# Two top-2 mixture-of-experts passes around a gated state-space layer

A Trainium2 kernel in raw Bass, and a series of changes to it. Each change is traced through the code, then its result is given.

The kernel normalises 4096 rows in eight chunks of 512, routes each row to two of eight experts, runs a gated state-space block on the result, and then routes and runs the experts a second time. The router builds one-hot tables on DVE and PE sums them in PSUM, from which DVE forms the slot indices `idx_i`. An expert pass walks 71 tiles of 128 slots: Pool gathers rows through the four `xg` buffers, PE forms the projections in PSUM, DVE and ACT take them from there, and Pool adds the scaled rows in `yb` into `x1_dram` or `out` by accumulating scatters. SP first fills `x1_dram` with `x` and stages the low parts of `w2` through `w2_lo_dram`. Semaphores order the engines: `xg_in` and `xg_tr` for the gathers, `ye_done` and `ye_ready` for the outputs, and `added`, which lets one scatter follow another.

## The inputs

The reference program's inputs, by name, type and shape:

~~~text
L0_attn_T: float32 [1, 4096, 256]
L0_attn_norm_scale: float32 [256]
L0_attn_in_w: float32 [512, 256]
L0_attn_in_b: float32 [512]
L0_attn_dw_w: float32 [256, 1, 3]
L0_attn_dw_b: float32 [256]
L0_attn_pw_w: float32 [256, 256]
L0_attn_pw_b: float32 [256]
L0_attn_f_win: float32 [64, 256]
L0_attn_f_wout: float32 [256, 64]
L0_attn_f_logA: float32 [64]
L0_attn_f_B: float32 [64]
L0_attn_f_C: float32 [64]
L0_attn_f_logdt: float32 []
L0_attn_b_win: float32 [64, 256]
L0_attn_b_wout: float32 [256, 64]
L0_attn_b_logA: float32 [64]
L0_attn_b_B: float32 [64]
L0_attn_b_C: float32 [64]
L0_attn_b_logdt: float32 []
L0_attn_out_w: float32 [256, 256]
L0_attn_out_b: float32 [256]
L0_ffn_Wg: float32 [256, 8]
L0_ffn_W11: float32 [8, 256, 512]
L0_ffn_W12: float32 [8, 256, 512]
L0_ffn_W2: float32 [8, 512, 256]
~~~

## The kernel

This version passes the check below. Parts that the changes do not touch are left out, as marked.

~~~python
from contextlib import ExitStack
import concourse.bass as bass
from concourse import mybir
F32 = mybir.dt.float32
F32R = mybir.dt.float32r
I32 = mybir.dt.int32
U32 = mybir.dt.uint32
BF16 = mybir.dt.bfloat16
ALU = mybir.AluOpType
ACT = mybir.ActivationFunctionType
AX = mybir.AxisListType
P = 128
L, D = 4096, 256
E, I, TOPK = 8, 512, 2
N = 64
DC, IC = D // P, I // P
NT = L // P
G = 4
CH = G * P
NCH = NT // G
ET = L * TOPK // P + E - 1
NQ = NT * TOPK
QB = 16
NQB = NQ // QB
ROWS = L + P
XG = 4
LN_EPS, RMS_EPS, SUM_EPS, A_EPS = 1e-5, 1e-6, 1e-8, 1e-6
C_NS, C_INB, C_DWW, C_DWB, C_PWB, C_LOGA, C_B, C_C, C_LOGDT = 0, 2, 6, 12, 14, 16, 17, 18, 19
NCOLS = 20
def build(nc, x, wg, w11, w12, w2, in_x, in_gate, pw, wint, woutt, out_wt, out_b, cols, out):
    ctx = ExitStack()
    with ctx:
        def sb(name, shape, dt=F32):
            return ctx.enter_context(nc.sbuf_tensor(name, shape, dt))
        def sem(name):
            return ctx.enter_context(nc.semaphore(name))
        xn_dram = nc.dram_tensor("xn_rows", [ROWS, D], F32, kind="Internal").ap()
        x1_dram = nc.dram_tensor("x1_rows", [ROWS, D], F32, kind="Internal").ap()
        gates_dram = nc.dram_tensor("gate_rows", [P * NT, E], F32, kind="Internal").ap()
        w11_lo_dram = nc.dram_tensor("w11_lo_rows", [P, E * DC * I], F32, kind="Internal").ap()
        w12_lo_dram = nc.dram_tensor("w12_lo_rows", [P, E * DC * I], F32, kind="Internal").ap()
        w2_lo_dram = nc.dram_tensor("w2_lo_rows", [P, E * IC * D], F32, kind="Internal").ap()
        w11_hi = sb("w11_hi", [P, E * DC, I], F32R)
        w12_hi = sb("w12_hi", [P, E * DC, I], F32R)
        with nc.sbuf_tensor("x_all", [P, NT, D], F32) as x_all:
# ... lines 46 to 66 left out
        ABAR, BBAR, UB, EXPA, DT, AA, ADT, DEN, RDEN, FRAC, ONE, UALL = range(12)
        with nc.sbuf_tensor("seq", [P, DC, L + 8], F32) as seq, nc.sbuf_tensor("gate", [P, DC, L], F32) as gate:
# ... lines 69 to 74 left out
        with nc.sbuf_tensor("states", [P, 2, CH], F32) as states:
# ... lines 76 to 78 left out
        with nc.sbuf_tensor("work", [P, 7168], F32) as work:
# ... lines 80 to 102 left out
        fence, table = sb("fence", [P, 1]), sb("table", [P, 1])
        def part(at, *shape):
            n = 1
            for s in shape:
                n *= s
            v = work[:, at:at + n]
            if len(shape) == 2:
                v = v.rearrange("p (a b) -> p a b", b=shape[1])
            if len(shape) == 3:
                v = v.rearrange("p (a b c) -> p a b c", b=shape[1], c=shape[2])
            return v
        xin = [part(b * 1024, G, D) for b in range(2)]
# ... lines 115 to 117 left out
        W = CH + 2
        xt1_hi = [lo2_place[:, b * DC * W:(b + 1) * DC * W].rearrange("p (c l) -> p c l", l=W) for b in range(2)]
        half1 = lo_place[:, L + 8:2 * (L + 8)]
        xt1_lo = [half1[:, at:at + DC * W].rearrange("p (c l) -> p c l", l=W) for at in (2048, 2048 + DC * W)]
        m_hi, m_lo = (half1[:, at:at + 3 * DC * P].rearrange("p (k c n) -> p k c n", k=3, c=DC) for at in (0, 3 * DC * P))
        gate_hi = ft_hi[1].rearrange("p c k -> p (c k)").rearrange("p (c n) -> p c n", c=DC)
        gate_lo = half1[:, 6 * DC * P:6 * DC * P + DC * D].rearrange("p (c n) -> p c n", c=DC)
        tap_w = seq[:, 1, 2048:2048 + 3 * DC * P].rearrange("p (k c n) -> p k c n", k=3, c=DC)
        t_rows, x2 = ([seq[:, 1, at + b * 1024:at + (b + 1) * 1024].rearrange("p (t d) -> p t d", d=D) for b in range(2)] for at in (0, 2048))
        def part16(at, *shape):
            n = 1
            for k in shape:
                n *= k
            v = work[:, at:at + n // 2].bitcast(BF16)
            if len(shape) == 2:
                v = v.rearrange("p (a b) -> p a b", b=shape[1])
            if len(shape) == 3:
                v = v.rearrange("p (a b c) -> p a b c", b=shape[1], c=shape[2])
            return v
        place_row = part16(0, P, QB)
        vals = part(1024, NT, E)
        top_e = part(1280, NT, E).bitcast(U32)
        onehot = part16(1536, TOPK, E, NT)
        chosen = part16(1792, E * NT)
        upto = part16(1920, E * NT)
        slot, shifted = part(1920, NQ), part(1920 + NQ, NQ)
        tile_q, place_q = part16(2048, NQ), part16(2080, NQ)
        small = part(2112, 48)
        sums = part(2304, 4 * NT)
        at_e = part(2160, E * NT)
        picked = part(2416, TOPK, NT, E)
        pair_tile = [part16(at, 2, ET, QB) for at in (5344, 2160)]
        pair_place = [part16(at, P, QB) for at in (3296, 4320)]
        tile_row = part16(6480, ET, QB)
        behind, ones = part16(6144, P), part16(6208, P)
        seg = part16(6272, E, NT)
        past_end, past_ends = part(1024, ET, E - 1), part(1024 + ET * (E - 1), ET)
        pw_sb = part(6144, DC, D)
        wint_sb = part(6656, DC, P)
        woutt_sb = part(6912, D)
        zeros = states[:, 0, 0:D]
        w2_piece = [a[:, h, :] for a in (in_sb, states) for h in range(2)]
        iota_i = xg[2][:, 0:P].bitcast(I32)
        bank = [ctx.enter_context(nc.psum_tensor(f"bank{k}", [P, 512], F32)) for k in range(8)]
        ps_t = bank[0:2]
        ps_p = bank[2:6]
        ps_l = bank[6]
        ps_u = bank[7]
        ps_x, ps_f = bank[0], bank[1]
# ... lines 167 to 170 left out
        w2_hi_ready, w2_lo_pool, w2_lo_dve, w2_lo_in = sem("w2_hi_ready"), sem("w2_lo_pool"), sem("w2_lo_dve"), sem("w2_lo_in")
        w2_lo_out = [sem(f"w2_lo_out{b}") for b in range(4)]
        tap_ready, m_done, m_step, m_ready, lo_step, xlo_ready = (sem(n) for n in ("tap_ready", "m_done", "m_step", "m_ready", "lo_step", "xlo_ready"))
        pool_const, const_ready = sem("pool_const"), sem("const_ready")
# ... lines 175 to 178 left out
        hi11_ready, hi12_ready, lo11_ready, lo12_ready, lo_out, lo_in, xt_step = (sem(n) for n in ("hi11_ready", "hi12_ready", "lo11_ready", "lo12_ready", "lo_out", "lo_in", "xt_step"))
        x1_out = sem("x1_out")
        x_in = [sem(f"x_in{b}") for b in range(2)]
        x_out = [sem(f"x_out{b}") for b in range(2)]
# ... lines 183 to 198 left out
        def rows(dram, c):
            return dram[bass.ds(c * CH, CH), :].rearrange("(j p) d -> p j d", p=P)
        RS = 33
        GATHERS = [(ET - p + XG - 1) // XG for p in range(XG)]
        W2_PIECES = E * IC // 2
        W2_POOL = W2_PIECES - 4
        @block.sync
        def _(sp):
            def load_x(c, b):
                sp.dma_start(x_all[:, bass.ds(c * G, G), :], rows(x, c)).then_inc(x_in[b], 16)
# ... lines 209 to 221 left out
            def load_w2(q):
                sp.dma_start(w2_raw[:, q * NT // 4:(q + 1) * NT // 4, :], w2[q * E // 4:(q + 1) * E // 4].rearrange("e (c p) d -> p (e c) d", p=P)).then_inc(s_w2[q], 16)
# ... lines 224 to 233 left out
            for k in range(W2_PIECES):
                if k < W2_POOL:
                    sp.wait_ge(w2_lo_pool, k + 1)
                else:
                    sp.wait_ge(w2_lo_dve, k - W2_POOL + 1)
                sp.dma_start(w2_lo_dram[:, k * 2 * D:(k + 1) * 2 * D], w2_piece[k % 4]).then_inc(w2_lo_out[k % 4], 16)
                if k == 3:
                    load_w2(3)
            sp.dma_start(x1_dram[0:L, :].rearrange("(p t) d -> p (t d)", p=P), x.rearrange("(p t) d -> p (t d)", p=P)).then_inc(x1_out, 16)
            for b in range(4):
                sp.wait_ge(w2_lo_out[b], 16 * (W2_PIECES // 4))
            sp.dma_start(inx_sb, in_x.rearrange("(c p) n -> p c n", p=P)).then_inc(s_attw, 16)
            sp.dma_start(ing_sb, in_gate.rearrange("(c p) n -> p c n", p=P)).then_inc(s_attw, 16)
            sp.dma_start(outw_sb[:], out_wt.rearrange("(c p) n -> p c n", p=P)).then_inc(s_attw, 16)
            sp.dma_start(outb_sb[:], out_b.to_broadcast([P, D])).then_inc(s_attw, 16)
            def load_w2_lo(r, e, b):
                n = e * 16 + E * 16 * r
                if not (isinstance(n, int) and n == 0):
                    sp.wait_ge(w2_lo_in, n)
                sp.dma_start(w2_lo[:, b * IC:(b + 1) * IC, :].bitcast(F32).rearrange("p c d -> p (c d)"),
                             w2_lo_dram[:, bass.ds(e * IC * D, IC * D)]).then_inc(w2_lo_in, 16)
            def first_w2_lo(r):
                sp.wait_ge(slots_ready, r + 1)
                for e in range(2):
                    load_w2_lo(r, e, e)
                sp.wait_ge(gates_ready, r + 1)
                sp.dma_start(gates_dram.rearrange("(p t) e -> p (t e)", p=P), logits[:].rearrange("p t e -> p (t e)")).then_inc(gates_out, 16)
# ... lines 261 to 318 left out
        def _(pool):
            step = 0
            def link(ins):
                nonlocal step
                step += 1
                ins.then_inc(pool_const, 1)
                pool.wait_ge(pool_const, step)
            nc.gpsimd.memset(zeros, 0.0)
            nc.gpsimd.memset(neg_half[:], -0.5)
# ... lines 328 to 330 left out
            nc.gpsimd.affine_select(out=ident[:], in_=ident[:], compare_op=ALU.not_equal, fill=1.0, base=0,
                                    pattern=[[-1, P]], channel_multiplier=1)
            nc.gpsimd.iota(e_row[:], pattern=[[1, E]], base=0, channel_multiplier=0, allow_small_or_imprecise_dtypes=True)
            nc.gpsimd.iota(pad_id[:], pattern=[[1, 1]], base=L + 1, channel_multiplier=1, allow_small_or_imprecise_dtypes=True)
            nc.gpsimd.iota(p_plus_1[:], pattern=[[1, 1]], base=1, channel_multiplier=1, allow_small_or_imprecise_dtypes=True)
            nc.gpsimd.iota(tile_of_q[:], pattern=[[1, NT], [0, TOPK]], base=0, channel_multiplier=0,
                           allow_small_or_imprecise_dtypes=True).then_inc(const_ready, 1)
            def rsqrt_ln(k, b):
                pool.wait_ge(mv_ready, k + 1)
                nc.gpsimd.tensor_tensor(vars_[:, b, 0, :], mv[:, b, :, 1], ln_eps[:], ALU.add).then_inc(rstd_step, 1)
                pool.wait_ge(rstd_step, k + 1)
                nc.gpsimd.tensor_tensor(rstd[:, b, 0, :], vars_[:, b, 0, :], neg_half[:], ALU.pow).then_inc(rstd_ready, 1)
            def rsqrt_rms(i, b):
                k = i + NCH
                pool.wait_ge(mv_ready, k + 1)
                nc.gpsimd.tensor_copy(x1_mean[:, bass.ds(i * G, G)], mv[:, b, :, 0])
                nc.gpsimd.tensor_tensor(vars_[:, b, 0, :], mv[:, b, :, 1], ln_eps[:], ALU.add).then_inc(kept, 1)
                nc.gpsimd.tensor_scalar(vars_[:, b, 1, :], mv[:, b, :, 1], 1.0 + RMS_EPS, LN_EPS * RMS_EPS, ALU.mult, ALU.add).then_inc(rstd_step, 1)
                pool.wait_ge(rstd_step, k + 1)
                nc.gpsimd.tensor_tensor(rstd[:, b, 1, :], vars_[:, b, 1, :], neg_half[:], ALU.pow).then_inc(rstd_ready, 1)
                pool.wait_ge(kept, i * 2 + 1)
                nc.gpsimd.tensor_tensor(x1_rstd[:, bass.ds(i * G, G)], vars_[:, b, 0, :], neg_half[:], ALU.pow).then_inc(kept, 1)
            def residual(i, m, b):
                pool.wait_ge(t_ready, i + 1)
                if not isinstance(m, int):
                    pool.wait_ge(x_out[b], m * 16)
                    pool.wait_ge(norm_ready, i + (2 * NCH - 1))
                nc.gpsimd.tensor_tensor(x2[b], xin[b], t_rows[b], ALU.add).then_inc(res_step, 1)
                pool.wait_ge(res_step, i + 1)
                nc.gpsimd.tensor_tensor(x2[b], x2[b], outb_sb[:].unsqueeze(1).to_broadcast([P, G, D]), ALU.add).then_inc(res_ready, 1)
            def route_consts(r):
                if r == 0:
                    pool.wait_ge(wct_ready, 1)
                else:
                    pool.wait_ge(o_done, NCH)
                nc.gpsimd.memset(ones, 1.0)
                nc.gpsimd.memset(behind, -1.0)
                link(nc.gpsimd.memset(seg, 1.0))
                nc.gpsimd.memset(seg[:, :, 0], 0.0)
                nc.gpsimd.affine_select(out=behind, in_=behind, compare_op=ALU.is_ge, fill=0.0, base=0,
                                        pattern=[[-1, P]], channel_multiplier=1).then_inc(route_const, 1)
                nc.gpsimd.iota(place_row, pattern=[[-1, P], [0, QB]], base=0, channel_multiplier=0, allow_small_or_imprecise_dtypes=True)
                nc.gpsimd.iota(tile_row, pattern=[[1, ET], [0, QB]], base=0, channel_multiplier=0,
                               allow_small_or_imprecise_dtypes=True).then_inc(route_const, 1)
            def experts(r):
                base = r * ET
                def gather(t):
                    if t >= XG:
                        pool.wait_ge(xg_tr, t + (base + 1 - XG))
                    nc.gpsimd.indirect_dma_start(xg[t % XG], None, xn_dram,
                                                 bass.IndirectOffsetOnAxis(ap=idx_i[:, t:t + 1], axis=0)).then_inc(xg_in[t % XG], 16)
                def gather_gates(t):
                    nc.gpsimd.indirect_dma_start(gates_in[:, t % XG * E:(t % XG + 1) * E], None, gates_dram,
                                                 bass.IndirectOffsetOnAxis(ap=idx_g[:, t:t + 1], axis=0)).then_inc(gates_here[t % XG], 16)
                def scatter(t):
                    pool.wait_ge(ye_ready, t + (base + 1))
                    if t + base > 0:
                        pool.wait_ge(added, 16 * (t + base))
                    nc.gpsimd.indirect_dma_start(x1_dram if r == 0 else out, bass.IndirectOffsetOnAxis(ap=idx_i[:, t:t + 1], axis=0), yb[t % 2], None,
                                                 compute_op=ALU.add).then_inc(added, 16)
                pool.wait_ge(slots_ready, r + 1)
                for b in range(2):
                    pool.wait_ge(xn_out[b], 16 * (NCH // 2) * (r + 1))
                pool.wait_ge(pads_out, 48)
                if r == 0:
                    pool.wait_ge(x1_out, 16)
                else:
                    for b in range(2):
                        pool.wait_ge(x_out[b], 16 * (NCH // 2))
                for t in range(XG):
                    gather(t)
                pool.wait_ge(gates_out, 16 * (r + 1))
                for t in range(XG):
                    gather_gates(t)
                for t in range(ET):
                    if t + XG < ET:
                        gather(t + XG)
                    if t >= 3:
                        scatter(t - 3)
                        if t + 1 >= XG and t + 1 < ET:
                            gather_gates(t + 1)
                for t in range(ET - 3, ET):
                    scatter(t)
            def low_part(e):
                k = slice(e * DC, (e + 1) * DC)
                pool.wait_ge(hi12_ready, e + 1)
                nc.gpsimd.tensor_tensor(w12_lo[:, k, :], w12_raw[:, k, :], w12_hi[:, k, :].bitcast(F32), ALU.subtract).then_inc(lo12_ready, 1)
            def low_w2(k):
                pool.wait_ge(w2_hi_ready, k + 1)
                nc.gpsimd.tensor_tensor(w2_piece[k % 4], w2_piece[k % 4], w2_hi[:, 2 * k:2 * k + 2, :].bitcast(F32).rearrange("p c d -> p (c d)"),
                                        ALU.subtract).then_inc(w2_lo_pool, 1)
            for k in range(NCH):
                rsqrt_ln(k, k % 2)
                if k >= 4:
# ... lines 425 to 434 left out
            experts(0)
            with pool.Fori(0, NCH // 2) as j:
                for b in range(2):
                    rsqrt_rms(j * 2 + b, b)
            pool.wait_ge(s_attw, 64)
            for b in range(2):
                residual(b, 0, b)
            with pool.Fori(0, NCH // 2 - 1) as j:
                for b in range(2):
                    rsqrt_ln(j * 2 + (b + 2 * NCH), b)
# ... lines 445 to 450 left out
        def _(act):
# ... lines 452 to 457 left out
            def rows_t(k, b):
                act.wait_ge(tr_done, k + 1)
                for h in range(DC):
                    last = nc.scalar.activation(xnt[b][:, h, :], ps_t[h][:], ACT.Copy)
                last.then_inc(xnt_ready, 1)
            def logits_out(n, c):
                act.wait_ge(logits_done, n + 1)
                nc.scalar.activation(logits[:, bass.ds(c * G, G), :].rearrange("p t e -> p (t e)"), ps_l[:, 0:G * E], ACT.Copy).then_inc(logits_copied, 1)
            def load_table(function):
                nc.scalar.activation(table[:], ssm[:, ONE:ONE + 1], function)
            def split_w2(pieces):
                for k in pieces:
# ... lines 470 to 473 left out
                    else:
                        act.wait_ge(w2_lo_out[b], m * 16)
                    split_w2_piece(k, b)
            def split_w2_piece(k, b):
                rows_k = w2_raw[:, 2 * k:2 * k + 2, :].rearrange("p c d -> p (c d)")
                nc.scalar.activation(w2_piece[b], rows_k, ACT.Copy)
                nc.scalar.activation(w2_hi[:, 2 * k:2 * k + 2, :].rearrange("p c d -> p (c d)"), rows_k, ACT.Copy).then_inc(w2_hi_ready, 1)
# ... lines 481 to 487 left out
            def experts(r):
                base = r * ET
                def hidden_high(t, p):
                    act.wait_ge(f_tr, t + (base + 1))
                    if not (isinstance(t, int) and t < 2):
                        act.wait_ge(ye_done, t + base)
                    nc.scalar.activation(ft_hi[p].rearrange("p c k -> p (c k)"), ps_f[:], ACT.Copy).then_inc(ft_hi_ready, 1)
                def output(t, h, q):
                    act.wait_ge(ye_done, t + (base + 2))
                    act.wait_ge(gates_here[q], (h + (r * GATHERS[q] + 1)) * 16)
                    if not (isinstance(t, int) and t < 2):
                        act.wait_ge(added, t * 16 + 16 * (base - 1))
                    both = act.value_load(eid[0:1, bass.ds(t + 2, 1)], min_val=0, max_val=E * E - 1)
                    e = (both >> (E - 1).bit_length()).with_bounds(min_val=0, max_val=E - 1)
                    nc.scalar.activation(yb[q % 2], ps_u[:, 0:D], ACT.Copy, scale=gates_in[:, bass.ds(e + q * E, 1)]).then_inc(ye_ready, 1)
                def tile(t, h, q):
                    p = q % 2
                    early = t if isinstance(t, int) else ET
                    act.wait_ge(g_done, t + (base + 1))
                    if early > 1:
                        act.wait_ge(f_step, t + (base - 1))
                    nc.scalar.activation(sg[p], ps_g[p][:], ACT.Sigmoid).then_inc(sg_ready, 1)
                    if early > 0:
                        hidden_high(t - 1, 1 - p)
                    if early > 1:
                        output(t - 2, h + (q - 2) // XG, (q - 2) % XG)
                act.wait_ge(slots_ready, r + 1)
                act.wait_ge(tiles_ready, r + 1)
                for t in range(XG):
                    tile(t, t // XG, t % XG)
                with act.Fori(0, ET // XG - 1) as h:
                    for q in range(XG):
                        tile(h * XG + (q + XG), h + 1, q)
                for t in range(ET // XG * XG, ET):
                    tile(t, t // XG, t % XG)
                hidden_high(ET - 1, (ET - 1) % 2)
                for t in range(ET - 2, ET):
                    output(t, t // XG, t % XG)
            def load_w11(e, b):
                k = bass.ds(e * DC, DC)
                act.dma_start(w11_raw[:, k, :], w11[bass.ds(e, 1)].rearrange("e (c p) i -> p (e c) i", p=P)).then_inc(w11_in[b], 16)
            def high_w11(e, m, b):
                k = bass.ds(e * DC, DC)
                act.wait_ge(w11_in[b], m * 16 + 16)
                nc.scalar.activation(w11_hi[:, k, :], w11_raw[:, k, :], ACT.Copy).then_inc(hi11_ready, 1)
            def high_w12(e, m, b):
                k = bass.ds(e * DC, DC)
                act.wait_ge(w12_in[b], m * 16 + 16)
                nc.scalar.activation(w12_hi[:, k, :], w12_raw[:, k, :], ACT.Copy).then_inc(hi12_ready, 1)
            def rows_out(k, b):
                act.wait_ge(norm_ready, k + 1)
                act.dma_start(rows(xn_dram, k), xn[b]).then_inc(xn_out[b], 16)
            def chunk(k, m, b):
                rows_out(k, 1 - b)
                rows_t(k, 1 - b)
                high_w11(k - 1, m, b)
                load_w11(k + 1, b)
                logits_out(k - 1, k - 1)
# ... lines 546 to 574 left out
            def gate_out(i):
                for jc in range(DC):
                    act.wait_ge(proj_done, i * DC + (jc + 1))
                    nc.scalar.activation(gate[:, jc, bass.ds(i * CH, CH)], ps_p[2 + jc][:], ACT.Sigmoid,
                                         bias=col[:, C_INB + DC + jc:C_INB + DC + jc + 1]).then_inc(xz_ready, 1)
# ... lines 580 to 587 left out
            def take_states(i, b, c):
                nc.scalar.activation(states[:, b, :], seq[:, 0, bass.ds(c * CH + 1, CH)], ACT.Copy).then_inc(states_in, 1)
# ... lines 590 to 600 left out
            def states_ahead(i, b, c):
                act.wait_ge(y_done, i - 1)
                act.wait_ge(bwd_done, i + 1)
                take_states(i, b, c)
# ... lines 605 to 632 left out
        def _(dve):
            def chain(sem_, start):
                at = [start]
                def link(ins, wait=True):
                    at[0] += 1
                    ins.then_inc(sem_, 1)
                    if wait:
                        dve.wait_ge(sem_, at[0])
                return link, at
            v = lambda k: ssm[:, k:k + 1]
# ... lines 643 to 656 left out
            def rows_of(b):
                return lambda t: xin[b][:, t, :]
            def ln_stats(k, b, src):
                for t in range(G):
# ... lines 661 to 667 left out
            def ln_apply(k, b, src, which=0):
                dve.wait_ge(rstd_ready, k + 1)
                for t in range(G):
                    last = nc.vector.tensor_scalar(xn[b][:, t, :], src(t), mv[:, b, t, 0:1], rstd[:, b, which, t:t + 1], ALU.subtract, ALU.mult)
                last.then_inc(norm_ready, 1)
            def router(r):
                dve.wait_ge(logits_copied, NCH * (r + 1))
                for b in range(2):
                    dve.wait_ge(xn_out[b], 16 * (NCH // 2) * (r + 1))
                    if r == 1:
                        dve.wait_ge(x_out[b], 16 * (NCH // 2))
                link, at = chain(route_step, r * RS)
                lg = logits[:]
                by_k = lambda a: a.rearrange("p t k -> p k t")
                flat = lambda a: a.rearrange("p t e -> p (t e)")
                for t in range(NT):
                    last = nc.vector.max(vals[:, t, :], lg[:, t, :])
# ... lines 685 to 687 left out
                link(last)
                link(nc.vector.tensor_tensor(onehot, by_k(top_e.bitcast(I32)[:, :, 0:TOPK]).unsqueeze(2).to_broadcast([P, TOPK, E, NT]),
                                             e_row[:].unsqueeze(1).unsqueeze(3).to_broadcast([P, TOPK, E, NT]), ALU.is_equal))
                of_k = [onehot[:, k].rearrange("p e t -> p (e t)") for k in range(TOPK)]
                link(nc.vector.tensor_tensor(chosen, of_k[0], of_k[1], ALU.add))
                dve.wait_ge(route_const, 2 * r + 1)
                nc.vector.tensor_tensor_scan(upto, seg.rearrange("p e t -> p (e t)"), chosen, 0.0, ALU.mult, ALU.add).then_inc(counts_ready, 1)
                nc.vector.tensor_tensor(lg, lg, vals[:, :, 0:1].to_broadcast([P, NT, E]), ALU.subtract).then_inc(below_max, 1)
                shift, shifted_sum, tiles, first, ends = (small[:, at_:at_ + E] for at_ in (0, 8, 17, 25, 33))
                one = ssm[:, ONE:ONE + 1].to_broadcast([P, E])
                up_to_tile = float(3 * 2 ** 29)
                link(nc.vector.memset(small[:, 16:17], 0.0))
                dve.wait_ge(ranks_done, r + 1)
                rank_ps, cnt = ps_u[:, 0:NT * E], ps_u[:, NT * E:NT * E + E]
                link(nc.vector.tensor_scalar(shift, cnt, P / 2 - 0.5, up_to_tile, ALU.add, ALU.add))
                link(nc.vector.tensor_scalar(tiles, shift, -up_to_tile, float(P), ALU.add, ALU.max))
                link(nc.vector.tensor_tensor_scan(first, one, small[:, 16:16 + E], 0.0, ALU.mult, ALU.add))
                link(nc.vector.tensor_tensor(at_e.rearrange("p (e t) -> p e t", e=E), rank_ps.rearrange("p (e t) -> p e t", e=E),
                                             first.unsqueeze(2).to_broadcast([P, E, NT]), ALU.add))
                link(nc.vector.tensor_tensor(picked, onehot.rearrange("p k e t -> p k t e"),
                                             at_e.rearrange("p (e t) -> p t e", e=E).unsqueeze(1).to_broadcast([P, TOPK, NT, E]), ALU.mult))
                link(nc.vector.reduce_sum(by_k(slot.rearrange("p (t k) -> p t k", k=TOPK)), picked, AX.X))
                link(nc.vector.tensor_scalar(shifted, slot, 0.5 - P / 2, up_to_tile, ALU.add, ALU.add))
                nc.vector.tensor_scalar(tile_q, shifted, -up_to_tile, 1.0 / P, ALU.add, ALU.mult)
                link(nc.vector.scalar_tensor_tensor(place_q, shifted, -up_to_tile, slot, ALU.add, ALU.subtract))
                dve.wait_ge(route_const, 2 * r + 2)
                for g in range(NQB):
                    b = g % 2
                    q = slice(g * QB, (g + 1) * QB)
                    across = lambda a, n: a[:, q].unsqueeze(1).to_broadcast([P, n, QB])
                    if g >= 2:
                        dve.wait_ge(inv_used, r * (NQB - 1) + g - 1)
                    here, of_tile = pair_tile[b][:, 0], pair_tile[b][:, 1]
                    link(nc.vector.tensor_tensor(here, tile_row, across(tile_q, ET), ALU.is_equal))
                    nc.vector.tensor_tensor(pair_place[b], place_row, across(place_q, P), ALU.is_equal)
                    link(nc.vector.tensor_tensor(of_tile, here, across(tile_of_q[:], ET), ALU.mult))
                    nc.vector.tensor_scalar(here, here, p_plus_1[:], None, ALU.mult).then_inc(oh_ready, 1)
                link(nc.vector.tensor_tensor_scan(ends, one, tiles, 0.0, ALU.mult, ALU.add))
                link(nc.vector.tensor_scalar(ends, ends, 1.0 / P, None, ALU.mult))
                link(nc.vector.tensor_tensor(past_end, tile_row[:, :, 0:1].to_broadcast([P, ET, E - 1]),
                                             ends[:, 0:E - 1].unsqueeze(1).to_broadcast([P, ET, E - 1]), ALU.is_ge))
                dve.wait_ge(inv_done, r + 1)
                inv_p, inv_t = ps_l[:, 0:ET], ps_l[:, ET:2 * ET]
                pad, token = at_e[:, 0:ET], at_e[:, ET:2 * ET]
                nc.vector.tensor_scalar(pad, inv_p, 0.0, pad_id[:], ALU.is_equal, ALU.mult)
                link(nc.vector.tensor_copy(token, inv_t))
                link(nc.vector.scalar_tensor_tensor(token, token, float(P), inv_p, ALU.mult, ALU.add))
                nc.vector.scalar_tensor_tensor(idx_i[:], token, -1.0, pad, ALU.add, ALU.add).then_inc(slots_ready, 1)
                link(nc.vector.reduce_sum(past_ends, past_end, AX.X))
                nc.vector.tensor_copy(tile_ends[:], ends)
# ... lines 738 to 749 left out
                link(nc.vector.reciprocal(share, divisor))
                nc.vector.scalar_tensor_tensor(lg, lg, 0.5, share.unsqueeze(2).to_broadcast([P, NT, E]), ALU.mult, ALU.mult).then_inc(gates_ready, 1)
                if r == 0:
                    for k in range(W2_POOL, W2_PIECES):
                        dve.wait_ge(w2_hi_ready, k + 1)
                        nc.vector.tensor_tensor(w2_piece[k % 4], w2_piece[k % 4], w2_hi[:, 2 * k:2 * k + 2, :].bitcast(F32).rearrange("p c d -> p (c d)"),
                                                ALU.subtract).then_inc(w2_lo_dve, 1)
                dve.wait_ge(slots_ready, r + 1)
                assert at[0] == (r + 1) * RS, at[0] - r * RS
            def experts(r):
                base = r * ET
                def rows_in(t, p):
                    dve.wait_ge(xg_tr, t + (base + 1))
                    hi, lo = (a[p].rearrange("p c k -> p (c k)") for a in (xt_hi, xt_lo))
                    nc.vector.tensor_copy(hi, ps_x[:, 0:D]).then_inc(xt_step, 1)
                    dve.wait_ge(xt_step, t + (base + 1))
                    nc.vector.tensor_tensor(lo, ps_x[:, 0:D], hi.bitcast(F32), ALU.subtract).then_inc(xt_ready, 1)
                def hidden_low(t, p):
                    dve.wait_ge(ft_hi_ready, t + (base + 1))
                    hi, lo = (a[p].rearrange("p c k -> p (c k)") for a in (ft_hi, ft_lo))
                    nc.vector.tensor_tensor(lo, ps_f[:], hi.bitcast(F32), ALU.subtract).then_inc(ft_ready, 1)
                def tile(t, p, first=False, last=False):
                    dve.wait_ge(sg_ready, t + (base + 1))
                    nc.vector.tensor_tensor(sg[p], sg[p], ps_g[p][:], ALU.mult).then_inc(f_step, 1)
                    if not last:
                        rows_in(t + 1, 1 - p)
                    if not first:
                        hidden_low(t - 1, 1 - p)
                    dve.wait_ge(f_step, t + (base + 1))
                    dve.wait_ge(v_done, t + (base + 1))
                    nc.vector.tensor_tensor(fu[p], sg[p], ps_v[p][:], ALU.mult).then_inc(f_ready, 1)
                rows_in(0, 0)
                tile(0, 0, first=True)
                with dve.Fori(0, ET // 2 - 1) as h:
                    tile(h * 2 + 1, 1)
                    tile(h * 2 + 2, 0)
                tile(ET - 2, 1)
                tile(ET - 1, 0, last=True)
                hidden_low(ET - 1, 0)
            def stats_x(k, j, b):
                dve.wait_ge(x_in[b], j * 16 + 16)
                ln_stats(k, b, x_of(k))
            def x_of(k):
                return lambda t: x_all[:, bass.ds(k * G + t, 1), :].rearrange("p a d -> p (a d)")
            def norm_x(k, j, b):
                dve.wait_ge(tr_done, k - 1)
                dve.wait_ge(xn_out[b], j * 16)
                ln_apply(k, b, x_of(k))
            def low_part(e):
                k = bass.ds(e * DC, DC)
                dve.wait_ge(hi11_ready, e + 1)
                nc.vector.tensor_tensor(w11_lo[:, k, :], w11_raw[:, k, :], w11_hi[:, k, :].bitcast(F32), ALU.subtract).then_inc(lo11_ready, 1)
# ... lines 802 to 826 left out
            def stats_x1(i, m, b):
                dve.wait_ge(x_in[b], m * 16 + 16 * (NCH // 2 + 1))
                ln_stats(i + NCH, b, rows_of(b))
            def norm_x1(i, b):
                dve.wait_ge(tr_done, i + (NCH - 1))
                ln_apply(i + NCH, b, rows_of(b), 1)
            def rows_low(i, b, last=False):
# ... lines 834 to 837 left out
                dve.wait_ge(lo_step, i + 1)
                zero = seq[:, 0, 0:DC].unsqueeze(2)
                for a in (xt1_hi, xt1_lo):
                    if isinstance(i, int) and i == 0:
# ... lines 842 to 848 left out
            def take_u(c, b):
                dve.wait_ge(u_done, c + 1)
                nc.vector.tensor_scalar(seq[:, 0, bass.ds(c * CH + 1, CH)], ps_u1[b][:], v(UALL), v(BBAR), ALU.add, ALU.mult).then_inc(u_ready, 1)
            def scan_forward(c):
                here = seq[0:N, 0, bass.ds(c * CH + 1, CH)]
                dve.wait_ge(u_ready, c + 1)
                dve.wait_ge(fwd_done, c + 1)
                nc.vector.tensor_tensor_scan(here, ssm[0:N, ABAR:ABAR + 1].to_broadcast([N, CH]), here,
                                             seq[0:N, 0, bass.ds(c * CH, 1)], ALU.mult, ALU.add).then_inc(fwd_done, 1)
# ... lines 858 to 915 left out
            def gate_y(i, c):
                dve.wait_ge(y_done, i + 1)
                for h in range(DC):
                    last = nc.vector.tensor_tensor(mix[:, h, :], gate[:, h, bass.ds(c * CH, CH)], ps_p[h][:], ALU.mult)
                last.then_inc(yg_ready, 1)
# ... lines 921 to 927 left out
            def stats_x2(i, b):
                dve.wait_ge(x2_ready, i + 1)
                ln_stats(i + 2 * NCH, b, x2_of(b))
            def x2_of(b):
                return lambda t: x2[b][:, t, :]
            def norm_x2(i, m, b):
                dve.wait_ge(tr_done, i + (2 * NCH - 1))
                dve.wait_ge(xn_out[b], m * 16 + 16 * (NCH // 2))
                ln_apply(i + 2 * NCH, b, x2_of(b))
# ... lines 937 to 958 left out
            experts(1)
        @block.tensor
        def _(pe):
            def transposes(k, b):
# ... lines 963 to 965 left out
                for t in range(G):
                    for h in range(DC):
                        last = nc.tensor.transpose(ps_t[h][:, t * P:(t + 1) * P], xn[b][:, t, h * P:(h + 1) * P], ident[:])
                last.then_inc(tr_done, 1)
            def route_chunk(k, n, b):
# ... lines 971 to 973 left out
                for t in range(G):
                    for h in range(DC):
                        last = nc.tensor.matmul(ps_l[:, t * E:(t + 1) * E], xnt[b][:, h, t * P:(t + 1) * P], wg_sb[:, h, :],
                                                start=(h == 0), stop=(h == DC - 1))
                last.then_inc(logits_done, 1)
            def fold():
                pe.wait_ge(s_setw, 48)
                pe.wait_ge(s_cols, 16)
                for dc in range(DC):
                    for ec in range(DC):
                        nc.tensor.matmul(ps_p[0][:, dc * P:(dc + 1) * P], pw_sb[:, ec, dc * P:(dc + 1) * P], wint_sb[:, ec, :],
                                         start=(ec == 0), stop=(ec == DC - 1))
                for ec in range(DC):
                    last = nc.tensor.matmul(ps_p[1][:, 0:1], wint_sb[:, ec, :], col[:, C_PWB + ec:C_PWB + ec + 1], start=(ec == 0), stop=(ec == DC - 1))
                last.then_inc(wct_done, 1)
            def router(r):
                pe.wait_ge(route_const, 2 * r + 1)
                pe.wait_ge(counts_ready, r + 1)
                nc.tensor.matmul(ps_u[:, 0:NT * E], behind, chosen, start=True, stop=False)
                mm = nc.tensor.matmul(ps_u[:, 0:NT * E], ones, upto, start=False, stop=True)
                if r == 0:
                    mm.then_inc(ye_done, 1)
                per_tile = upto.rearrange("p (e t) -> p t e", t=NT)
                nc.tensor.matmul(ps_u[:, NT * E:NT * E + E], ones, per_tile[:, NT - 1, :], start=True, stop=True).then_inc(ranks_done, 1)
                for g in range(NQB):
                    b = g % 2
                    pe.wait_ge(oh_ready, r * NQB + g + 1)
                    for q in range(QB):
                        last = nc.tensor.matmul(ps_l[:, 0:2 * ET], pair_place[b][:, :, q], pair_tile[b][:, :, :, q],
                                                start=(g == 0 and q == 0), stop=(g == NQB - 1 and q == QB - 1))
                    last.then_inc(inv_done if g == NQB - 1 else inv_used, 1)
            def experts(r):
                base = r * ET
                def rows_in(h, p):
                    pe.wait_ge(xg_in[p], (h + (r * GATHERS[p] + 1)) * 16)
                    for c in range(DC):
                        last = nc.tensor.transpose(ps_x[:, c * P:(c + 1) * P], xg[p][:, c * P:(c + 1) * P], ident[:])
                    last.then_inc(xg_tr, 1)
                def up(p, w_hi_sb, w_lo_sb, dst, e, done):
                    for c in range(DC):
                        of = lambda w: w[:, bass.ds(e * DC + c, 1), :].rearrange("p a i -> p (a i)")
                        parts = ((xt_hi, w_hi_sb), (xt_hi, w_lo_sb), (xt_lo, w_hi_sb))
                        for n, (xt, w) in enumerate(parts):
                            last = nc.tensor.matmul(dst[p][:], xt[p][:, c, :], of(w), start=(c == 0 and n == 0),
                                                    stop=(c == DC - 1 and n == len(parts) - 1))
                    last.then_inc(done, 1)
                def hidden_in(t, p):
                    if not (isinstance(t, int) and t == 0):
                        pe.wait_ge(ft_ready, t + base)
                    pe.wait_ge(f_ready, t + (base + 1))
                    for c in range(IC):
                        last = nc.tensor.transpose(ps_f[:, c * P:(c + 1) * P], fu[p][:, c * P:(c + 1) * P], ident[:])
                    last.then_inc(f_tr, 1)
                def down(t, p, e):
                    if r == 0 and isinstance(t, int) and t == 0:
                        pe.wait_ge(w2_hi_ready, W2_PIECES)
                    pe.wait_ge(w2_lo_in, e * 16 + (16 + E * 16 * r))
                    if isinstance(t, int) and t == ET - 1:
# ... lines 1032 to 1034 left out
                    for c in range(IC):
# ... lines 1036 to 1038 left out
                        for n, (f, w) in enumerate(parts):
                            last = nc.tensor.matmul(ps_u[:, 0:D], f[p][:, c, :], w, start=(c == 0 and n == 0),
                                                    stop=(c == IC - 1 and n == len(parts) - 1))
                    last.then_inc(ye_done, 1)
                def experts_of(t):
                    both = pe.value_load(eid[0:1, bass.ds(t, 1)], min_val=0, max_val=E * E - 1)
                    return both & (E - 1), (both >> (E - 1).bit_length()).with_bounds(min_val=0, max_val=E - 1)
                def tile(t, h, q):
                    p = q % 2
                    e, e_before = experts_of(t)
                    early = t if isinstance(t, int) else ET
                    pe.wait_ge(xt_ready, t + (base + 1))
                    up(p, w11_hi, w11_lo, ps_g, e, g_done)
                    if early != ET - 1:
                        rows_in(h + (q + 1) // XG, (q + 1) % XG)
                    if early > 0:
                        hidden_in(t - 1, 1 - p)
                    up(p, w12_hi, w12_lo, ps_v, e, v_done)
                    if early > 1:
                        down(t - 2, p, e_before)
# ... lines 1059 to 1112 left out
            def ssm_in(c, b, last=False):
                pe.wait_ge(xlo_ready, c + (1 if last else 2))
                if not (isinstance(c, int) and c < 2):
                    pe.wait_ge(u_ready, c - 1)
# ... lines 1117 to 1195 left out
def kernel(**inputs):
# ... lines 1197 to 1215 left out
    ins = [nc.dram_tensor(k, v.shape, mybir.dt.from_np(v.dtype), kind="ExternalInput").ap() for k, v in arrays.items()]
    out = nc.dram_tensor("out_rows", [ROWS, D], F32, kind="ExternalOutput").ap()
# ... lines 1218 to 1221 left out
~~~

## The check

Each version is built for the chip and then run in the instruction-level simulator with its race detector on. The run must end, and the outputs must be finite and agree with the reference within bounds. A version can fail by a data race (a PSUM bank conflict among them), a semaphore race, a deadlock, NaN or inf, wrong values, a read of memory that it has not written, or a refusal by the build. The simulator fills memory that was never written with NaN and refuses most reads of bytes that still belong to an earlier tile.

## Change 1, to the kernel above

~~~diff
--- before.py
+++ after.py
@@ -403,6 +403,8 @@
                 for t in range(XG):
                     gather_gates(t)
                 for t in range(ET):
+                    if t >= 3:
+                        scatter(t - 3)
                     if t + XG < ET:
                         gather(t + XG)
                     if t >= 3:
~~~

In Pool's `experts`, a call `scatter(t - 3)` is put ahead of `gather(t + XG)` for `t >= 3`, and the call already standing after the gather is kept. Two things are to be checked: whether each tile's rows in `yb` are added to `x1_dram` or `out` exactly once, and whether `added` at `16 * (t + base)` still means that all earlier scatters have landed.

At t = 3 of `experts(0)`, Pool runs `scatter(0)`, then `gather(7)`, then the kept `scatter(0)`. Both scatters read `yb[0]` and take their rows from `idx_i[:, 0:1]`, so both add into the same rows of `x1_dram`. Tiles 0 to 67 are scattered twice and tiles 68 to 70 once. The rows are not added exactly once.

The wait on `added` sits under `if t + base > 0:`, and here `t + base` is 0 for both calls. The second one waits only for `ye_ready` at 1, which the first already passed, and `gather(7)` between them waits for `xg_tr` at 4. So the second accumulate is issued while the first may still be in flight. The Trainium skill, "DMA: Bandwidth & Descriptors", states that an accumulate reads its destination and writes it later, and that sharing a queue does not make a later DMA wait for an earlier one's write. The second scatter's read of `x1_dram` races with the first one's write.

The doubled increments also let `16 * (t + base)` be reached after half the scatters, but this first pair is met before that.

Verdict: it fails with a data race.

Result: the version failed with a data race.

~~~text
RaceCondition: Single-core race (core 0)
READ(x1_rows) without proper synchronization with prior op WRITE(x1_rows) that updates added to 16, but this READ only waited on added >= 0. Both are SDMA packets (numbered per (queue, engine) ring, over the whole run, in the order their producers registered them): prior is packet #11 on SWDGE queue 0 (qPoolDynamic) engine 0; current is packet #13 on SWDGE queue 0 (qPoolDynamic) engine 0: same ring (engine 0), but no packet from #11 up to (not including) #13 carries DMB, and a bit on the later packet itself orders nothing before it. Remedy: DMB on the earlier packet (or one between them) if th [cut]
[cut]
~~~

## Change 2, to the kernel above

This one passes the check and is taken as given; later changes start from it.

~~~diff
--- before.py
+++ after.py
@@ -133,8 +133,10 @@
                 v = v.rearrange("p (a b) -> p a b", b=shape[1])
             if len(shape) == 3:
                 v = v.rearrange("p (a b c) -> p a b c", b=shape[1], c=shape[2])
+            if len(shape) == 4:
+                v = v.rearrange("p (a b c d) -> p a b c d", b=shape[1], c=shape[2], d=shape[3])
             return v
-        place_row = part16(0, P, QB)
+        place_row = part16(0, P, TOPK)
         vals = part(1024, NT, E)
         top_e = part(1280, NT, E).bitcast(U32)
         onehot = part16(1536, TOPK, E, NT)
@@ -146,9 +148,9 @@
         sums = part(2304, 4 * NT)
         at_e = part(2160, E * NT)
         picked = part(2416, TOPK, NT, E)
-        pair_tile = [part16(at, 2, ET, QB) for at in (5344, 2160)]
-        pair_place = [part16(at, P, QB) for at in (3296, 4320)]
-        tile_row = part16(6480, ET, QB)
+        pair_tile = [part16(at, 2, QB // TOPK, ET, TOPK) for at in (5344, 2160)]
+        pair_place = [part16(at, QB // TOPK, P, TOPK) for at in (3296, 4320)]
+        tile_row = part16(6480, ET, TOPK)
         behind, ones = part16(6144, P), part16(6208, P)
         seg = part16(6272, E, NT)
         past_end, past_ends = part(1024, ET, E - 1), part(1024 + ET * (E - 1), ET)
@@ -369,8 +371,8 @@
                 nc.gpsimd.memset(seg[:, :, 0], 0.0)
                 nc.gpsimd.affine_select(out=behind, in_=behind, compare_op=ALU.is_ge, fill=0.0, base=0,
                                         pattern=[[-1, P]], channel_multiplier=1).then_inc(route_const, 1)
-                nc.gpsimd.iota(place_row, pattern=[[-1, P], [0, QB]], base=0, channel_multiplier=0, allow_small_or_imprecise_dtypes=True)
-                nc.gpsimd.iota(tile_row, pattern=[[1, ET], [0, QB]], base=0, channel_multiplier=0,
+                nc.gpsimd.iota(place_row, pattern=[[-1, P], [0, TOPK]], base=0, channel_multiplier=0, allow_small_or_imprecise_dtypes=True)
+                nc.gpsimd.iota(tile_row, pattern=[[1, ET], [0, TOPK]], base=0, channel_multiplier=0,
                                allow_small_or_imprecise_dtypes=True).then_inc(route_const, 1)
             def experts(r):
                 base = r * ET
@@ -392,9 +394,7 @@
                 for b in range(2):
                     pool.wait_ge(xn_out[b], 16 * (NCH // 2) * (r + 1))
                 pool.wait_ge(pads_out, 48)
-                if r == 0:
-                    pool.wait_ge(x1_out, 16)
-                else:
+                if r == 1:
                     for b in range(2):
                         pool.wait_ge(x_out[b], 16 * (NCH // 2))
                 for t in range(XG):
@@ -403,10 +403,11 @@
                 for t in range(XG):
                     gather_gates(t)
                 for t in range(ET):
+                    if t >= 3:
+                        scatter(t - 3)
                     if t + XG < ET:
                         gather(t + XG)
                     if t >= 3:
-                        scatter(t - 3)
                         if t + 1 >= XG and t + 1 < ET:
                             gather_gates(t + 1)
                 for t in range(ET - 3, ET):
@@ -714,12 +715,13 @@
                 for g in range(NQB):
                     b = g % 2
                     q = slice(g * QB, (g + 1) * QB)
-                    across = lambda a, n: a[:, q].unsqueeze(1).to_broadcast([P, n, QB])
+                    across = lambda a, n: a[:, q].rearrange("p (t k) -> p t k", k=TOPK).unsqueeze(2).to_broadcast([P, QB // TOPK, n, TOPK])
+                    rows_ = lambda a, n: a.unsqueeze(1).to_broadcast([P, QB // TOPK, n, TOPK])
                     if g >= 2:
                         dve.wait_ge(inv_used, r * (NQB - 1) + g - 1)
                     here, of_tile = pair_tile[b][:, 0], pair_tile[b][:, 1]
-                    link(nc.vector.tensor_tensor(here, tile_row, across(tile_q, ET), ALU.is_equal))
-                    nc.vector.tensor_tensor(pair_place[b], place_row, across(place_q, P), ALU.is_equal)
+                    link(nc.vector.tensor_tensor(here, rows_(tile_row, ET), across(tile_q, ET), ALU.is_equal))
+                    nc.vector.tensor_tensor(pair_place[b], rows_(place_row, P), across(place_q, P), ALU.is_equal)
                     link(nc.vector.tensor_tensor(of_tile, here, across(tile_of_q[:], ET), ALU.mult))
                     nc.vector.tensor_scalar(here, here, p_plus_1[:], None, ALU.mult).then_inc(oh_ready, 1)
                 link(nc.vector.tensor_tensor_scan(ends, one, tiles, 0.0, ALU.mult, ALU.add))
@@ -778,6 +780,9 @@
                     dve.wait_ge(f_step, t + (base + 1))
                     dve.wait_ge(v_done, t + (base + 1))
                     nc.vector.tensor_tensor(fu[p], sg[p], ps_v[p][:], ALU.mult).then_inc(f_ready, 1)
+                if r == 0:
+                    for b in (2, 3):
+                        dve.wait_ge(w2_lo_out[b], 16 * (W2_PIECES // 4))
                 rows_in(0, 0)
                 tile(0, 0, first=True)
                 with dve.Fori(0, ET // 2 - 1) as h:
@@ -999,7 +1004,7 @@
                     b = g % 2
                     pe.wait_ge(oh_ready, r * NQB + g + 1)
                     for q in range(QB):
-                        last = nc.tensor.matmul(ps_l[:, 0:2 * ET], pair_place[b][:, :, q], pair_tile[b][:, :, :, q],
+                        last = nc.tensor.matmul(ps_l[:, 0:2 * ET], pair_place[b][:, q // TOPK, :, q % TOPK], pair_tile[b][:, :, q // TOPK, :, q % TOPK],
                                                 start=(g == 0 and q == 0), stop=(g == NQB - 1 and q == QB - 1))
                     last.then_inc(inv_done if g == NQB - 1 else inv_used, 1)
             def experts(r):
~~~

## Change 3, on top of change 2

~~~diff
--- before.py
+++ after.py
@@ -386,6 +386,8 @@
                                                  bass.IndirectOffsetOnAxis(ap=idx_g[:, t:t + 1], axis=0)).then_inc(gates_here[t % XG], 16)
                 def scatter(t):
                     pool.wait_ge(ye_ready, t + (base + 1))
+                    if t + base == 0:
+                        pool.wait_ge(x1_out, 16)
                     if t + base > 0:
                         pool.wait_ge(added, 16 * (t + base))
                     nc.gpsimd.indirect_dma_start(x1_dram if r == 0 else out, bass.IndirectOffsetOnAxis(ap=idx_i[:, t:t + 1], axis=0), yb[t % 2], None,
~~~

Pool's `scatter` gains a wait for `x1_out` to reach 16, taken only when `t + base` is 0. Two things are to be checked: whether the copy of `x` into `x1_dram` has landed before any accumulating scatter touches those rows, and whether the first gathers into `xg`, issued ahead of this wait, are ordered by other semaphores after every earlier use of that memory.

SP's copy of `x` into `x1_dram` raises `x1_out` by 16, its full count. With r == 0, `base` is 0, so `t + base == 0` is `scatter(0)`, and its wait stands ahead of its `indirect_dma_start`. Scatters 1 to 70 follow it in Pool's stream and wait for `added` at 16 * t, so every add into `x1_dram` comes after the landed copy. The wait can always be met: it follows `ye_ready` at 1, which needs `down(0)`, which needs `w2_lo_in` at 16 or more, and SP issues that load below the copy.

Gathers 0 to 3 are issued behind `slots_ready` at 1, both `xn_out` at 64 and `pads_out` at 48. DVE raises `slots_ready` in `router(0)`, which itself began after `logits_copied` reached 8. Gathers 4 to 6 wait for `xg_tr` at 1 to 3, the transposes that emptied `xg[0]` to `xg[2]`. `scatter(0)` comes only at t = 3, after these seven. The new wait stands behind them in Pool's stream, so it removes and moves none of the waits that guard `xg`.

Verdict: it passes the check.

Result: the version passed the check.

## Change 4, on top of change 2

~~~diff
--- before.py
+++ after.py
@@ -394,7 +394,9 @@
                 for b in range(2):
                     pool.wait_ge(xn_out[b], 16 * (NCH // 2) * (r + 1))
                 pool.wait_ge(pads_out, 48)
-                if r == 1:
+                if r == 0:
+                    pool.wait_ge(x1_out, 16)
+                else:
                     for b in range(2):
                         pool.wait_ge(x_out[b], 16 * (NCH // 2))
                 for t in range(XG):
~~~

Pool's `experts` again waits for `x1_out` to reach 16 when `r == 0`, before its first gathers, and keeps the `x_out` waits for the other pass. Two things are to be checked: whether SP can issue the copy that raises `x1_out` without needing anything Pool does after this wait, and whether every scatter into `x1_dram` is ordered after that copy has landed.

Before the copy, SP's loop over sixteen pieces waits for `w2_lo_pool` up to 12 and `w2_lo_dve` up to 4. DVE raises `w2_lo_dve` in `router(0)`, ahead of its `experts(0)`, where the waits on `w2_lo_out` stand. Pool's `experts` raises no `w2_lo_pool`. Inside it, `scatter(0)` needs `ye_ready` at 1, hence `down(0)`, hence `w2_lo_in` at 16, and SP issues that load only below the loop and the copy. So `scatter(0)` already demands that the twelve Pool pieces were made ahead of `experts(0)`. What Pool issues between the restored wait and `scatter(0)` is gathers, whose `xg_in` and `gates_here` are awaited in the experts of PE and ACT. The copy is issued without them, and no circle closes.

`x1_out` reaches 16 only when the whole copy has landed. All 71 scatters with r == 0 stand below the wait in Pool's stream, and each after the first also waits for `added` at 16 * t. With r == 1 the destination is `out`. Every add into `x1_dram` therefore follows the copy.

Verdict: it passes the check.

Result: the version passed the check.
